# A change to a kernel

A Trainium2 kernel in raw Bass. Each change is traced through the code before it is run; then its result is given, and at the end why.

## The inputs

From the reference program:

~~~python
kernel_name = 'mk_gnn_preln_d2_gnn_r8_ef33e6'
~~~

The reference program's inputs, by name, type and shape:

~~~text
x: float32 [6250, 128]
src: int32 [206250]
dst: int32 [206250]
edge_weight: float32 [206250]
L0_gnn_W1: float32 [128, 128]
L0_gnn_b1: float32 [128]
L0_gnn_W2: float32 [128, 1]
L0_gnn_b2: float32 [1]
L0_gnn_W4: float32 [128, 128]
L0_gnn_b4: float32 [128]
L1_gnn_W1: float32 [128, 128]
L1_gnn_b1: float32 [128]
L1_gnn_gamma1: float32 [128]
L1_gnn_beta1: float32 [128]
L1_gnn_W2: float32 [128, 128]
L1_gnn_b2: float32 [128]
L1_gnn_gamma2: float32 [128]
L1_gnn_beta2: float32 [128]
~~~

## The kernel

This version passes the check below. Parts that the changes do not touch are left out, as marked.

~~~python
from contextlib import ExitStack
from functools import partial
import concourse.bass as bass
from concourse import mybir
F32, BF16, I32 = mybir.dt.float32, mybir.dt.bfloat16, mybir.dt.int32
ALU = mybir.AluOpType
ACT = mybir.ActivationFunctionType
AX = mybir.AxisListType
N = 6250
F = 128
E = 206250
P = 128
EPS = 1e-5
K = 8
GE = K * P
NG = -(-E // GE)
NG += NG % 2
assert NG % 4 == 2
NIT = NG // 2
NGP = NG + 2
EP = NGP * GE
GPP = 2
GROWS = NGP // GPP
U = 2
KU = K // U
TB = 4
NB = -(-(N + P) // (TB * P))
NT = NB * TB
NP = NT * P
NODE_TILES = -(-N // P)
QUADS = NG // 4
LAG = 4
XPARTS = (0, 4, 9, NB)
EARLY = QUADS - LAG
LATE = NODE_TILES - EARLY - 1
LAST = NODE_TILES - 1
OWN_STEPS = (6, 6, 7)
C_W, C_ONE, C_EW = F, F + 1, F + 2
AW = F + 3
NCH = NG * K
def ds(start, size):
    return bass.ds(start, size)
def build_program(nc, x, src, dst, ew, c, out):
    table0 = nc.dram_tensor("table0", (NP, 2 * F), F32).ap()
    pwin_d = nc.dram_tensor("pwin_d", (NP, 3 * F), BF16).ap()
    table1 = nc.dram_tensor("table1", (NODE_TILES * P, F), F32).ap()
    table2 = nc.dram_tensor("table2", (NODE_TILES * P, F), F32).ap()
    sums0 = nc.dram_tensor("sums0", (NP, AW), F32).ap()
    sums1 = nc.dram_tensor("sums1", (NP, F), F32).ap()
    sums2 = nc.dram_tensor("sums2", (NP, F), F32).ap()
    relp_d = nc.dram_tensor("relp_d", (EP,), F32).ap()
    relr_d = nc.dram_tensor("relr_d", (EP,), BF16).ap()
    base_d = nc.dram_tensor("base_d", (NGP,), F32).ap()
    fits_d = nc.dram_tensor("fits_d", (GROWS,), F32).ap()
    ctx = ExitStack()
    with ctx:
        def sb(name, shape, dt=F32):
            return ctx.enter_context(nc.sbuf_tensor(name, shape, dt))
        def pb(name, shape, dt=F32):
            return ctx.enter_context(nc.psum_tensor(name, shape, dt))
        def sem(name):
            return ctx.enter_context(nc.semaphore(name))
        X = sb("X", [P, NT, F])
        A = sb("A", [P, NT, AW])
        H = sb("H", [P, NT, F])
        Q = sb("Q", [P, NT, F])
        G = sb("G", [P, NT, F])
# ... lines 68 to 72 left out
        SP_E = GPP * GE
# ... lines 74 to 78 left out
        relr_all = a_f32[0:GROWS, SP_E:SP_E + SP_E // 2].bitcast(BF16)
        stats_x = a_f32[:, SP_E + SP_E // 2:SP_E + SP_E // 2 + NT * 6].rearrange("p (t c) -> p t c", c=6)
        ident = sb("ident", [P, P])
        iota_row = sb("iota_row", [P, P])
# ... lines 83 to 86 left out
        WG = [sb("WG1", [P, F]), sb("WG2", [P, F])]
        vec = {n: sb("v_" + n, [P, F]) for n in ("b1", "w2", "b4", "c1", "gm1", "bt1", "c2", "gm2", "bt2")}
        b2col = sb("b2col", [P, 1])
        basef = sb("basef", [GROWS, GPP])
# ... lines 91 to 104 left out
        hT = sb("hT", [P, TB, P])
        tst = [sb(f"tst{b}", [P, TB, F]) for b in range(2)]
        idx = [sb(f"idx{b}", [P, K], I32) for b in range(2)]
        relp = [sb(f"relp{b}", [P, K]) for b in range(2)]
# ... lines 109 to 119 left out
        V = [sb(f"V{b}", [P, K, AW]) for b in range(2)]
        R = [sb(f"R{b}", [P, AW]) for b in range(2)]
        pres = [diff, gated]
        pw3 = [oh[b][:, :, :].rearrange("p a b -> p (a b)").bitcast(BF16)[:, 0:TB * 3 * F]
               .rearrange("p (t c) -> p t c", t=TB) for b in range(2)]
        stage_a = [stage, eqm[:, 0:TB, :]]
# ... lines 126 to 151 left out
        psT_a = [psT, psE[0]]
        psP_a = [psO[:, 0:TB // 2, :].rearrange("p a (b f) -> p (a b) f", f=F),
                 psA[0][:, :].rearrange("p (t f) -> p t f", f=F)]
        psQ_a = [psO[:, TB // 2:TB, :].rearrange("p a (b f) -> p (a b) f", f=F),
                 psA[1][:, :].rearrange("p (t f) -> p t f", f=F)]
        ld_edge = sem("ld_edge")
        ld_x = [sem(f"ld_x{part}") for part in range(len(XPARTS) - 1)]
        ld_const = sem("ld_const")
        ld_h = sem("ld_h")
        iotas = sem("iotas")
        passed = sem("passed")
        ident_ready = sem("ident_ready")
        pro = sem("pro")
        flag_ready = sem("flag_ready")
        base_ready = sem("base_ready")
        base_stored = sem("base_stored")
        base_back = sem("base_back")
        rel_made = sem("rel_made")
        rel_stored = sem("rel_stored")
        zeros_ready = sem("zeros_ready")
        zeroed = sem("zeroed")
        tables_ready = [sem(f"tables_ready{n}") for n in range(3)]
        pass_done = [sem(f"pass_done{n}") for n in range(3)]
        out_stored = sem("out_stored")
        def node_sems(tag, names):
            return {n: sem(f"{n}_{tag}") for n in names.split()}
        turned = "stage_ready tr_done hT_ready mm_done out_done row_stored "
        nodes = [
            node_sems("a", "own stage_ready tr_done hT_ready p_mm q_mm pw1_made p_made pres_made q_out pool_own pw_made"),
            node_sems("b", "sums_back own var_ready sd_ready normed " + turned),
            node_sems("c", "sums_back own var_ready sd_ready normed " + turned),
            node_sems("d", "sums_back own var_ready sd_ready normed"),
        ]
        stat, sd, norm, rs = sem("stat"), sem("sd"), sem("norm"), sem("rs")
        h_stored = [sem("h_stored0"), sem("h_stored1")]
        p_stored = [sem("p_stored0"), sem("p_stored1")]
        win_stored = [sem("win_stored0"), sem("win_stored1")]
        def pass_sems(n):
            pairs = "idx_ready rel_ready oh_ready acc_done R_ready stored "
            pairs += "pwin_ready ohT_ready psE_ready psE_free z_ready" if n == 0 else "eq"
            s = {name: [sem(f"{name}{n}_{b}") for b in range(2)] for name in pairs.split()}
            s["rows_ready"] = [sem(f"rows_ready{n}_{u}") for u in range(2 * U)]
            s["rows_used"] = [sem(f"rows_used{n}_{u}") for u in range(2 * U)]
            if n == 0:
                s["gated"], s["sig"] = sem("gated0"), sem("sig0")
                s["g_z"], s["g_w"] = s["gated"], s["sig"]
            s["g_nodes"], s["g_edges"] = s["rel_ready"]
            s["g_rows"], s["g_sums"], s["g_put"] = s["rows_ready"][0:3]
            s["g_v"], s["g_new"], s["g_free"] = s["rows_used"][0:3]
            s["g_own"], s["g_mm"] = s["oh_ready"]
            return s
        passes = [pass_sems(n) for n in range(3)]
        tables = [table0, table1, table2]
        sums = [sums0, sums1, sums2]
        widths = [AW, F, F]
        def blk(t, i):
            return t[:, ds(i * TB, TB), :]
        def per_node(t, i):
            return t[:, ds(i * TB, TB)].unsqueeze(2).broadcast_to([P, TB, F])
        def per_feature(v):
            return v[:, :].unsqueeze(1).broadcast_to([P, TB, F])
        def rows_of(t, i):
            return t[ds(i * (TB * P), TB * P), :].rearrange("(t p) f -> p t f", p=P)
        def by_group(t):
            return t.rearrange("r (g e) -> r g e", g=GPP)
        def tile_of(t, i, q):
            return t[:, ds(i * TB + q, 1), 0:F].rearrange("p a f -> p (a f)")
        def all_rows(t):
            return t.rearrange("(t p) f -> p t f", p=P)
        def wait_apart(e, *waits):
            for semaphore, value in waits:
                e.wait_ge(semaphore, value)
            e.sem_inc(passed, 1)
        def is_windowed(e):
            e.wait_ge(flag_ready, 1)
            return e.value_load(flag[0:1, 0:1], min_val=0, max_val=1) > 0
        def tile_at(t, at, q):
            return t[:, ds(at + q, 1), 0:F].rearrange("p a f -> p (a f)")
        def in_quads(e, pair, tile_steps):
            def quad(q, steps):
                for r in range(2):
                    def step(u):
                        if 4 * r + u in steps:
                            steps[4 * r + u](q - LAG, 1, q - LAG)
                    pair(q * 2 + r, False, step)
            with e.Fori(0, LAG) as q:
                quad(q, {})
            with e.Fori(LAG, QUADS) as q:
                quad(q, tile_steps)
            with e.Fori(NIT - 1, NIT) as i:
                pair(i, True, lambda u: None)
        def first_node(e, g):
            return e.value_load(first_i[:, ds(g, 1)], min_val=0, max_val=N)
        block = ctx.enter_context(nc.Block())
        @block.sync
        def _(sp):
            def load_idx(s, g, b):
                sp.dma_start(idx[b][:, :], src[ds(g * GE, GE)].rearrange("(p j) -> p j", j=K)).then_inc(s["idx_ready"][b], 16)
            two = lambda a: a.rearrange("(g e) -> g e", e=GPP * GE)
            for part in range(len(XPARTS) - 1):
                at = slice(XPARTS[part] * TB, XPARTS[part + 1] * TB)
                sp.dma_start(X[:, at, :], all_rows(x)[:, at, :]).then_inc(ld_x[part], 16)
            sp.dma_start(dst_i, two(dst[0:EP])).then_inc(ld_edge, 16)
            sp.dma_start(nxt_i, two(dst[1:EP + 1])).then_inc(ld_edge, 16)
            for b in range(2):
                load_idx(passes[0], b, b)
            s = nodes[0]
            def store_h(i, b):
                wait_apart(sp, (s["stage_ready"], i + 1))
                sp.dma_start(rows_of(table0, i)[:, :, F:2 * F], stage_a[b][:, :, :]).then_inc(h_stored[b], 16)
            def store_window_parts(i, b):
                wait_apart(sp, (s["pw_made"], i + 3))
                sp.dma_start(rows_of(pwin_d, i), pw3[b]).then_inc(win_stored[b], 16)
            def store_pair(j, blocks=2, ahead=2, first=False):
                for b in range(blocks):
                    i = 2 * j + b
                    wait_apart(sp, (s["p_made"], i + 1))
                    sp.dma_start(rows_of(table0, i)[:, :, 0:F], tst[b][:, :, :]).then_inc(p_stored[b], 16)
                    if b < ahead:
                        store_h(i + 2, b)
                    if not (first and b == 0):
                        store_window_parts(i - 1, 1 - b)
            store_h(0, 0)
            store_h(1, 1)
            store_pair(0, first=True)
            store_pair(1)
            store_pair(2)
            sp.wait_ge(base_ready, 1)
            sp.dma_start(base_d.rearrange("(g e) -> g e", e=GPP), basef[:, :]).then_inc(base_stored, 16)
            sp.dma_start(fits_d.rearrange("(g e) -> g e", e=1), fits[:, :]).then_inc(base_stored, 16)
            sp.wait_ge(base_stored, 32)
            sp.dma_start(base_all, base_d.partition_broadcast(P)).then_inc(base_back, 16)
            sp.dma_start(slack[:, 0:GROWS], fits_d.rearrange("(a g) -> a g", a=1)).then_inc(base_back, 16)
            store_pair(3)
            sp.wait_ge(rel_made, 1)
            sp.dma_start(two(relp_d), relp_all).then_inc(rel_stored, 16)
            sp.dma_start(two(relr_d), relr_all).then_inc(rel_stored, 16)
            store_pair(4)
            store_pair(NB // 2 - 1, ahead=1)
            store_pair(NB // 2, blocks=1, ahead=0)
            for b in range(2):
                sp.wait_ge(h_stored[b], 16 * ((NB + 1 - b) // 2 + 1))
                sp.wait_ge(p_stored[b], 16 * ((NB + 1 - b) // 2 + 1))
            sp.sem_inc(tables_ready[0], 1)
            store_window_parts(NB - 1, 0)
            for b in range(2):
                sp.wait_ge(win_stored[b], 16 * ((NB + 1 - b) // 2 + 1))
            sp.wait_ge(rel_stored, 32)
            def load_rel(n, s, g, b):
                part = lambda a: a[ds(g * GE, GE)]
                if n == 0:
                    sp.dma_start(relr[b][:, :], part(relr_d).partition_broadcast(P)).then_inc(s["rel_ready"][b], 16)
                sp.dma_start(relp[b][:, :], part(relp_d).rearrange("(p j) -> p j", j=K)).then_inc(s["rel_ready"][b], 16)
                sp.dma_start(eww[b][:, :], part(ew).rearrange("(p j) -> p j", j=K)).then_inc(s["rel_ready"][b], 16)
            def load_pwin(s, first, b):
                sp.dma_start(pwin[b][:, :], pwin_d[ds(first, P), :]).then_inc(s["pwin_ready"][b], 16)
            def load_pair(n, i, before):
                s = passes[n]
                for b in range(2):
                    before(b)
                    g = 2 * i + (b + 2)
                    for u in (U * b, U * b + 1):
                        sp.wait_ge(s["rows_ready"][u], (i + 1) * 16 * KU)
                    load_idx(s, g, b)
                    wait_apart(sp, (s["oh_ready"][b], i + 2))
                    load_rel(n, s, g, b)
                    if n == 0:
                        first = first_node(sp, g)
                        wait_apart(sp, (s["psE_free"][1], 2 * i + (b + 2)))
                        load_pwin(s, first, b)
            def sums_in(n, t, m, k):
                tiles = sums[n][ds(t * P, m * P), :].rearrange("(t p) f -> p t f", p=P)
                sp.dma_start(A[:, ds(t, m), 0:widths[n]], tiles).then_inc(nodes[n + 1]["sums_back"], 16)
            def rows_out(n, t, m, k):
                s = nodes[n + 1]
                if n < 2:
                    wait_apart(sp, (s["out_done"], k + 2))
                    into = tables[n + 1][ds(t * P, m * P), :].rearrange("(t p) f -> p t f", p=P)
                    sp.dma_start(into, G[:, ds(t, m), :]).then_inc(s["row_stored"], 16)
                else:
                    wait_apart(sp, (s["normed"], k + 2))
                    into = out[ds(t * P, m * P), :].rearrange("(t p) f -> p t f", p=P)
                    sp.dma_start(into, H[:, ds(t, m), :]).then_inc(out_stored, 16)
            def last_rows_out(n, t, k):
                if n < 2:
                    rows_out(n, t, NODE_TILES - t, k)
                else:
                    m = NODE_TILES - 1 - t
                    if m:
                        rows_out(n, t, m, k)
                    sp.wait_ge(nodes[3]["normed"], k + 2)
                    sp.dma_start(out[(t + m) * P:N, :], H[0:N - (t + m) * P, t + m, :]).then_inc(out_stored, 16)
            windowed = is_windowed(sp)
            with sp.If(windowed):
                for n in range(3):
# ... lines 347 to 353 left out
                    if n == 0:
                        sp.dma_start(H[:, :, :], all_rows(table0)[:, :, F:2 * F]).then_inc(ld_h, 16)
                    if n:
                        sp.wait_ge(nodes[n]["row_stored"], 16 * (EARLY + 2))
                        sp.sem_inc(tables_ready[n], 1)
                    def quad(q, tile_in, tile_out):
                        def traffic(b):
                            if b == 0 and tile_in:
                                wait_apart(sp, (s["stored"][1], q * 32 - 16))
                                sums_in(n, q - LAG, 1, q - LAG)
                        def traffic2(b):
                            if b == 0 and tile_out:
                                rows_out(n, q - (LAG + 1), 1, q - (LAG + 1))
                        load_pair(n, q * 2, traffic)
                        load_pair(n, q * 2 + 1, traffic2)
                    with sp.Fori(0, LAG) as q:
                        quad(q, False, False)
                    with sp.Fori(LAG, LAG + 1) as q:
                        quad(q, True, False)
                    with sp.Fori(LAG + 1, QUADS) as q:
                        quad(q, True, True)
                    def last_traffic(b):
                        if b == 1:
                            rows_out(n, EARLY - 1, 1, EARLY - 1)
                            sp.wait_ge(s["stored"][1], 16 * NIT)
                            sums_in(n, EARLY, LATE, EARLY)
                    with sp.Fori(NIT - 1, NIT) as i:
                        load_pair(n, i, last_traffic)
                    for b in range(2):
# ... lines 383 to 392 left out
            with sp.Else():
                for b in range(2):
                    sp.wait_ge(passes[0]["idx_ready"][b], 16)
                sp.dma_start(H[:, :, :], all_rows(table0)[:, :, F:2 * F]).then_inc(ld_h, 16)
                sp.wait_ge(zeros_ready, 1)
                for n in range(3):
                    with sp.Fori(0, NB) as i:
                        part = sums[n][ds(i * (TB * P), TB * P), :].rearrange("(p r) c -> p (r c)", p=P)
                        sp.dma_start(part, zeros[:, 0:TB * widths[n]]).then_inc(zeroed, 16)
                sp.wait_ge(zeroed, 16 * 3 * NB)
                for n in range(3):
                    s = passes[n]
                    with sp.Fori(0, NCH) as k:
                        sp.wait_ge(s["g_free"], k + 1)
                        part = lambda a: a[ds(k * P, P)].rearrange("(p a) -> p a", a=1)
                        sp.dma_start(g_src, part(src)).then_inc(s["g_nodes"], 16)
                        sp.dma_start(g_dst, part(dst)).then_inc(s["g_nodes"], 16)
                        sp.dma_start(g_ew, part(ew)).then_inc(s["g_edges"], 16)
                        sp.dma_start(g_row, dst[ds(k * P, P)].partition_broadcast(P)).then_inc(s["g_edges"], 16)
                    sp.wait_ge(pass_done[n], 1)
                    with sp.Fori(0, NB - 1) as k:
                        sums_in(n, k * TB, TB, k)
                        rows_out(n, k * TB, TB, k)
                    sums_in(n, (NB - 1) * TB, TB, NB - 1)
                    last_rows_out(n, (NB - 1) * TB, NB - 1)
                    if n < 2:
                        sp.wait_ge(nodes[n + 1]["row_stored"], 16 * NB)
                        sp.sem_inc(tables_ready[n + 1], 1)
                sp.wait_ge(out_stored, 16 * NB)
        @block.gpsimd
        def _(pool):
            small_ok = dict(allow_small_or_imprecise_dtypes=True)
            pool.iota(iota_row[:, :], pattern=[[1, P]], base=0, channel_multiplier=0, **small_ok).then_inc(iotas, 1)
            pool.iota(iota_col[:, :], pattern=[[0, 1]], base=0, channel_multiplier=1, **small_ok).then_inc(iotas, 1)
            pool.iota(need[:, :], pattern=[[P, EARLY]], base=P, channel_multiplier=0, **small_ok).then_inc(iotas, 1)
            pool.iota(iota_dif[:, :], pattern=[[-1, P]], base=0, channel_multiplier=1, **small_ok).then_inc(iotas, 1)
            s = nodes[0]
            pool.sem_inc(s["pw_made"], 2)
            def split_pair(j, blocks=2):
                for b in range(blocks):
                    i = 2 * j + b
                    wait_apart(pool, (s["pres_made"], i + 3), (win_stored[b], 16 * j + 16))
                    pool.tensor_copy(pw3[b][:, :, F:2 * F], pres[b][:, :, :]).then_inc(s["pool_own"], 1)
                    wait_apart(pool, (s["pool_own"], i + 1))
                    pool.tensor_tensor(pw3[b][:, :, 2 * F:3 * F], pres[b][:, :, :], pw3[b][:, :, F:2 * F], ALU.subtract)\
                        .then_inc(s["pw_made"], 1)
            with pool.Fori(0, NB // 2) as j:
                split_pair(j)
            split_pair(NB // 2, 1)
            windowed = is_windowed(pool)
            for n in range(3):
                s = passes[n]
                width = 2 * F if n == 0 else F
                pool.wait_ge(tables_ready[n], 1)
                with pool.If(windowed):
                    with pool.Fori(0, NIT) as i:
                        for b in range(2):
                            for h in range(U):
                                u = U * b + h
                                wait_apart(pool, (s["idx_ready"][b], (i + 1) * 16), (s["rows_used"][u], i + 1))
                                for j in range(KU):
                                    pool.indirect_dma_start(
                                        out=rows[u][:, j, 0:width], out_offset=None, in_=tables[n],
                                        in_offset=bass.IndirectOffsetOnAxis(ap=idx[b][:, h * KU + j:h * KU + j + 1], axis=0),
                                    ).then_inc(s["rows_ready"][u], 16)
                with pool.Else():
                    with pool.Fori(0, NCH) as k:
                        wait_apart(pool, (s["g_nodes"], (k + 1) * 32))
                        pool.indirect_dma_start(
                            out=g_from[:, 0:width], out_offset=None, in_=tables[n],
                            in_offset=bass.IndirectOffsetOnAxis(ap=g_src, axis=0)).then_inc(s["g_rows"], 16)
                        if n == 0:
# ... lines 465 to 479 left out
        def _(act):
# ... lines 481 to 484 left out
            act.dma_start(WG[1][:, :], c["L1_gnn_W2"]).then_inc(ld_const, 16)
            act.dma_start(vec["w2"][:, :], c["L0_gnn_W2"].rearrange("f a -> (f a)").partition_broadcast(P)).then_inc(ld_const, 16)
            act.dma_start(b2col[:, :], c["L0_gnn_b2"].partition_broadcast(P)).then_inc(ld_const, 16)
            for v, name in (("b1", "L0_gnn_b1"), ("b4", "L0_gnn_b4"), ("c1", "L1_gnn_b1"), ("gm1", "L1_gnn_gamma1"),
                            ("bt1", "L1_gnn_beta1"), ("c2", "L1_gnn_b2"), ("gm2", "L1_gnn_gamma2"), ("bt2", "L1_gnn_beta2")):
                act.dma_start(vec[v][:, :], c[name].partition_broadcast(P)).then_inc(ld_const, 16)
            s = nodes[0]
            NH = NB // 2
            def deviations(part):
                lo, hi = XPARTS[part] * TB, XPARTS[part + 1] * TB
                act.wait_ge(stat, part + 1)
                act.activation(rstd[:, lo:hi], rstd[:, lo:hi], ACT.Sqrt).then_inc(sd, 1)
                act.wait_ge(rs, part + 1)
            def relu_a(j, i, b):
                act.wait_ge(s["tr_done"], i + 1)
                act.wait_ge(h_stored[b], 16 * j + 16)
                for t in range(TB):
                    at = ds(i * TB + t, 1)
                    done = act.activation(stage_a[b][:, t, :], tile_of(X, i, t), ACT.Relu, bias=nmr[:, at], scale=rstd[:, at])
                done.then_inc(s["stage_ready"], 1)
            def turned_a(i, b):
                act.wait_ge(s["tr_done"], i + 3)
                act.wait_ge(s["q_mm"], i + 1)
                act.activation(hT_a[b][:, :, :], psT_a[b][:, :, :], ACT.Copy).then_inc(s["hT_ready"], 1)
            def product_a(i, b):
                act.wait_ge(s["q_mm"], i + 3)
                act.activation(blk(Q, i), psQ_a[b], ACT.Copy).then_inc(s["q_out"], 1)
            def pair_a(j, blocks=2, relus=2, turns=2):
                for b in range(blocks):
                    i = 2 * j + b
                    if b < relus:
                        relu_a(j + 1, i + 2, b)
                    if b < turns:
                        turned_a(i + 1, 1 - b)
                    product_a(i, b)
            act.sem_inc(s["q_mm"], 2)
            act.sem_inc(s["tr_done"], 2)
            for b in range(2):
                act.sem_inc(h_stored[b], 16)
# ... lines 524 to 528 left out
            deviations(1)
            with act.Fori(1, 3) as j:
                pair_a(j)
            deviations(2)
            with act.Fori(3, NH - 1) as j:
                pair_a(j)
            pair_a(NH - 1, relus=1)
            pair_a(NH, blocks=1, relus=0, turns=0)
            act.wait_ge(ld_const, 16 * 12)
            def deviation(n, t, m, k):
                s = nodes[n + 1]
                act.wait_ge(s["var_ready"], k + 1)
                c = 2 if n == 0 else 1
                act.activation(sdev[:, 0:m, 0:c], var[:, 0:m, 0:c], ACT.Sqrt).then_inc(s["sd_ready"], 1)
            def relu(n, t, m, k):
                s = nodes[n + 1]
                act.wait_ge(s["normed"], k + 2)
                if n == 0:
                    for q in range(m):
                        done = act.activation(stage[:, q, :], tile_at(X, t, q), ACT.Relu, bias=nmrb[:, q:q + 1],
                                              scale=inv[:, q, 0:1])
                else:
                    done = act.activation(stage[:, 0:m, :], gated[:, 0:m, :], ACT.Relu)
                done.then_inc(s["stage_ready"], 1)
            def turned_rows(n, t, m, k):
                s = nodes[n + 1]
                act.wait_ge(s["tr_done"], k + 1)
                act.activation(hT[:, 0:m, :], psT[:, 0:m, :], ACT.Copy).then_inc(s["hT_ready"], 1)
            def act_pass(n, tile_steps):
                s = passes[n]
# ... lines 559 to 579 left out
                def store_window(i, b):
                    g = 2 * i + b
                    first = first_node(act, g)
                    act.wait_ge(s["acc_done"][b], i + 2)
                    act.wait_ge(s["stored"][b], (i + 1) * 16)
                    act.activation(R[b][:, 0:w], psA[b][:, 0:w], ACT.Copy).then_inc(s["R_ready"][b], 1)
                    act.wait_ge(s["R_ready"][b], i + 2)
                    act.wait_ge(s["stored"][1 - b], (i + (1 + b)) * 16)
                    act.dma_start(sums[n][ds(first, P), :], R[b][:, 0:w]).then_inc(s["stored"][b], 16)
# ... lines 589 to 622 left out
            with act.Else():
                for n in range(3):
                    s = passes[n]
                    if n == 0:
                        with act.Fori(0, NCH) as k:
                            act.wait_ge(s["g_z"], k + 1)
                            act.activation(g_v[:, C_W:C_W + 1], g_z, ACT.Sigmoid, bias=b2col[:, 0:1]).then_inc(s["g_w"], 1)
                    with act.Fori(0, NB) as k:
                        deviation(n, k * TB, TB, k)
                        if n < 2:
# ... lines 633 to 635 left out
        def _(pe):
            pe.wait_ge(ident_ready, 48)
            s = nodes[0]
            def turn_a(i, b):
                pe.wait_ge(s["stage_ready"], i + 1)
                pe.wait_ge(s["hT_ready"], i + 1)
                for t in range(TB):
                    done = pe.transpose(psT_a[b][:, t, :], stage_a[b][:, t, :], ident[:, :])
                done.then_inc(s["tr_done"], 1)
            def products_a(i, b):
                pe.wait_ge(s["hT_ready"], i + 3)
                pe.wait_ge(s["pres_made"], i + 1)
                for t in range(TB):
                    done = pe.matmul(psP_a[b][:, t, :], hT_a[b][:, t, :], W14[:, 0:F], start=True, stop=True)
                done.then_inc(s["p_mm"], 1)
                pe.wait_ge(s["q_out"], i + 1)
                for t in range(TB):
                    done = pe.matmul(psQ_a[b][:, t, :], hT_a[b][:, t, :], W14[:, F:2 * F], start=True, stop=True)
                done.then_inc(s["q_mm"], 1)
            for name in ("hT_ready", "pres_made", "q_out"):
                pe.sem_inc(s[name], 2)
            turn_a(0, 0)
            with pe.Fori(0, NB // 2) as j:
                for b in range(2):
                    turn_a(2 * j + b + 1, 1 - b)
                    products_a(2 * j + b, b)
            products_a(NB - 1, 0)
            pe.wait_ge(ld_const, 16 * 12)
            pe.wait_ge(s["pres_made"], NB + 2)
            pe.wait_ge(s["q_out"], NB + 2)
            def turn(n, t, m, k):
                s = nodes[n + 1]
                pe.wait_ge(s["stage_ready"], k + 1)
                for q in range(m):
                    done = pe.transpose(psT[:, q, :], stage[:, q, :], ident[:, :])
                done.then_inc(s["tr_done"], 1)
            def product(n, t, m, k):
                s = nodes[n + 1]
                pe.wait_ge(s["hT_ready"], k + 1)
                pe.wait_ge(s["out_done"], k + 1)
                for q in range(m):
                    done = pe.matmul(psO[:, q, 0:F], hT[:, q, :], WG[n][:, :], start=True, stop=True)
                done.then_inc(s["mm_done"], 1)
            def pe_pass(n, tile_steps):
# ... lines 680 to 686 left out
                def at_dst(i, b, h, back):
                    i = i + back
                    pe.wait_ge(s["ohT_ready"][b], i + 1)
                    pe.wait_ge(s["pwin_ready"][b], (i + 1) * 16)
                    pe.wait_ge(s["psE_free"][h], 2 * i + (b + 1))
                    for j in range(KU):
                        for part in range(3):
                            done = pe.matmul(psE[h][:, j, :], ohT[b][:, h * KU + j, :],
                                             pwin[b][:, part * F:(part + 1) * F],
                                             start=(part == 0), stop=(part == 2))
                    done.then_inc(s["psE_ready"][h], 1)
                def sum_unit(i, b, h):
                    u = U * b + h
                    if n == 0:
                        pe.wait_ge(s["rows_used"][u], i + 2)
                    else:
                        pe.wait_ge(s["rows_ready"][u], (i + 1) * 16 * KU)
                    for j in range(KU):
                        jj = h * KU + j
                        value = V[b][:, jj, 0:w] if n == 0 else rows[u][:, j, 0:F]
                        done = pe.matmul(psA[b][:, 0:w], oh[b][:, jj, :], value, start=(jj == 0), stop=False)
                    if n:
                        done.then_inc(s["rows_used"][u], 1)
# ... lines 710 to 734 left out
                        for step in steps.values():
                            step(n, *call)
            with pe.Else():
                for n in range(3):
                    s = passes[n]
                    w = widths[n]
                    with pe.Fori(0, NCH) as k:
                        pe.wait_ge(s["g_v"], k + 1)
                        pe.matmul(psA[0][:, 0:w], g_eq, g_v[:, 0:w], start=True, stop=True).then_inc(s["g_mm"], 1)
                    if n < 2:
                        with pe.Fori(0, NB) as k:
                            turn(n, k * TB, TB, k)
                            product(n, k * TB, TB, k)
        @block.vector
        def _(dve):
            for b in range(2):
                dve.memset(V[b][:, :, C_ONE:C_ONE + 1], 1.0)
            dve.wait_ge(iotas, 4)
            dve.tensor_scalar(below[:, :], iota_dif[:, :], 0.0, None, ALU.is_gt)
            s = nodes[0]
            def statistics(part):
                lo, hi = XPARTS[part], XPARTS[part + 1]
                dve.wait_ge(ld_x[part], 16)
                with dve.Fori(lo, hi) as i:
                    for q in range(TB):
                        done = dve.bn_stats(stats_x[:, ds(i * TB + q, 1), :].rearrange("p a c -> p (a c)"), tile_of(X, i, q))
                    done.then_inc(s["own"], 1)
                dve.wait_ge(s["own"], hi + part)
                for t in range(lo * TB, hi * TB):
                    done = dve.bn_aggr(mv[:, t, :], stats_x[:, t, :])
                done.then_inc(s["own"], 1)
                dve.wait_ge(s["own"], hi + part + 1)
                at = slice(lo * TB, hi * TB)
                dve.tensor_scalar(rstd[:, at].unsqueeze(2), mv[:, at, 1:2], EPS, None, ALU.add).then_inc(stat, 1)
                dve.wait_ge(sd, part + 1)
                dve.reciprocal(rstd[:, at], rstd[:, at]).then_inc(norm, 1)
                dve.wait_ge(norm, part + 1)
                dve.scalar_tensor_tensor(nmr[:, at].unsqueeze(2), mv[:, at, 0:1], -1.0, rstd[:, at].unsqueeze(2),
                                         ALU.mult, ALU.mult).then_inc(rs, 1)
            def rows_pair(j, blocks=2):
                for b in range(blocks):
                    i = 2 * j + b
                    dve.wait_ge(s["p_mm"], i + 1)
                    dve.wait_ge(win_stored[b], 16 * j + 16)
                    dve.tensor_copy(pw3[b][:, :, 0:F], psP_a[b]).then_inc(s["pw1_made"], 1)
                    dve.wait_ge(p_stored[b], 16 * j + 16)
                    dve.tensor_tensor(tst[b][:, :, :], psP_a[b], per_feature(vec["b1"]), ALU.subtract).then_inc(s["p_made"], 1)
                    dve.wait_ge(s["pw1_made"], i + 1)
                    dve.wait_ge(s["pw_made"], i + 1)
                    dve.tensor_tensor(pres[b][:, :, :], psP_a[b], pw3[b][:, :, 0:F], ALU.subtract).then_inc(s["pres_made"], 1)
            for b in range(2):
                dve.sem_inc(p_stored[b], 16)
                dve.sem_inc(win_stored[b], 16)
            statistics(0)
            dve.wait_ge(ld_const, 16 * 12)
            rows_pair(0)
            statistics(1)
            rows_pair(1)
            statistics(2)
            rows_pair(2)
            dve.wait_ge(ld_edge, 32)
            dve.tensor_copy(basef[:, :].unsqueeze(2), by_group(dst_i)[:, :, 0:1]).then_inc(pro, 1)
            dve.tensor_tensor(gap, nxt_i, dst_i, ALU.subtract).then_inc(pro, 1)
            dve.wait_ge(pro, 1)
            dve.tensor_tensor(span[:, :].unsqueeze(2), by_group(dst_i)[:, :, GE - 1:GE], basef[:, :].unsqueeze(2),
                              ALU.subtract).then_inc(pro, 1)
            dve.wait_ge(pro, 3)
            dve.tensor_reduce(small[:, 0:1], gap, AX.X, ALU.min).then_inc(pro, 1)
            dve.tensor_reduce(small[:, 1:2], span[:, :], AX.X, ALU.max).then_inc(pro, 1)
            dve.wait_ge(pro, 5)
            dve.tensor_scalar(small[:, 2:3], small[:, 1:2], -1.0, float(P - 1), ALU.mult, ALU.add).then_inc(pro, 1)
            dve.wait_ge(pro, 6)
            dve.tensor_tensor(fits[:, :], small[:, 2:3], small[:, 0:1], ALU.min).then_inc(base_ready, 1)
            rows_pair(3)
            for q in range(GPP):
                dve.tensor_scalar(by_group(relp_all)[:, q, :], by_group(dst_i)[:, q, :], basef[:, q:q + 1], None,
                                  ALU.subtract)
                done = dve.tensor_scalar(by_group(relr_all)[:, q, :].rearrange("r (j p) -> r p j", j=K),
                                         by_group(dst_i)[:, q, :].rearrange("r (p j) -> r p j", j=K),
                                         basef[:, q:q + 1], None, ALU.subtract)
            done.then_inc(rel_made, 1)
            with dve.Fori(4, NB // 2) as j:
                rows_pair(j)
            dve.memset(delta[:, 0:1], 0.0)
            dve.wait_ge(base_back, 32)
            dve.tensor_tensor(delta[:, 1:NGP], base_all[:, 1:NGP], base_all[:, 0:NGP - 1], ALU.subtract).then_inc(pro, 1)
            dve.tensor_copy(first_i[:, :], base_all[0:1, :])
            at = GROWS
            dve.tensor_tensor(slack[:, at:at + EARLY], base_all[0:1, 4 * (LAG - 1):4 * (QUADS - 1):4], need[:, :], ALU.subtract)
            at += EARLY
            dve.wait_ge(pro, 7)
            dve.tensor_scalar(slack[:, at:at + NG - 1], delta[0:1, 1:NG], -1.0, float(P), ALU.mult, ALU.add)
            at += NG - 1
            dve.tensor_scalar(slack[:, at:at + 1], base_all[0:1, 0:1], -1.0, None, ALU.mult)
            dve.tensor_scalar(slack[:, at + 1:at + 2], base_all[0:1, NG - 2:NG - 1], float(LAST * P), None,
                              ALU.subtract).then_inc(pro, 1)
            dve.wait_ge(pro, 8)
            dve.tensor_reduce(worst[:, :], slack, AX.X, ALU.min).then_inc(pro, 1)
            dve.wait_ge(pro, 9)
            dve.tensor_scalar(flag[:, :], worst[:, :], 0.0, None, ALU.is_ge).then_inc(flag_ready, 1)
            rows_pair(NB // 2, 1)
            def node_sums(n, t, m, k):
                s = nodes[n + 1]
                own = lambda step: (s["own"], k * OWN_STEPS[n] + step)
                these = ds(t, m)
                dve.wait_ge(s["sums_back"], 16 * k + 16)
                dve.wait_ge(s["normed"], k + 1)
                if n == 0:
                    dve.wait_ge(ld_h, 16)
                    dve.tensor_tensor(Q[:, these, :], Q[:, these, :], vec["b4"][:, :].unsqueeze(1).broadcast_to([P, m, F]),
                                      ALU.add).then_inc(s["own"], 1)
                    dve.wait_ge(*own(1))
                    for q in range(m):
                        sum_w, count = (A[:, ds(t + q, 1), c:c + 1].rearrange("p a f -> p (a f)") for c in (C_W, C_ONE))
                        dve.scalar_tensor_tensor(tile_at(H, t, q), tile_at(H, t, q), sum_w, tile_at(A, t, q),
                                                 ALU.mult, ALU.subtract)
                        done = dve.scalar_tensor_tensor(tile_at(Q, t, q), tile_at(Q, t, q), count, tile_at(X, t, q),
                                                        ALU.mult, ALU.add)
                    done.then_inc(s["own"], 1)
                    dve.wait_ge(*own(2))
                    dve.tensor_tensor(X[:, these, :], H[:, these, :], Q[:, these, :], ALU.add).then_inc(s["own"], 1)
                    into = X
                else:
                    dve.tensor_tensor(A[:, these, 0:F], A[:, these, 0:F], G[:, these, :], ALU.add).then_inc(s["own"], 1)
                    dve.wait_ge(*own(1))
                    for q in range(m):
                        done = dve.scalar_tensor_tensor(tile_at(H, t, q), tile_at(A, t, q), dinv[:, ds(t + q, 1)],
                                                        vec[f"c{n}"][:, :], ALU.mult, ALU.add)
                    done.then_inc(s["own"], 1)
                    into = H
                z = 1 if n == 0 else 0
                wait_apart(dve, own(2 + z))
                for q in range(m):
                    done = dve.bn_stats(stats[:, q, :], tile_at(into, t, q))
                done.then_inc(s["own"], 1)
                wait_apart(dve, own(3 + z))
                for q in range(m):
                    done = dve.bn_aggr(mvb[:, q, :], stats[:, q, :])
                done.then_inc(s["own"], 1)
                dve.wait_ge(*own(4 + z))
                if n == 0:
                    dve.tensor_scalar(var[:, 0:m, 1:2], A[:, these, C_EW:C_EW + 1], 1.0, None, ALU.add)
                dve.tensor_scalar(var[:, 0:m, 0:1], mvb[:, 0:m, 1:2], EPS, None, ALU.add).then_inc(s["var_ready"], 1)
            def node_norm(n, t, m, k):
# ... lines 879 to 889 left out
                for q in range(m):
                    done = dve.scalar_tensor_tensor(diff[:, q, :], tile_at(H, t, q), mvb[:, q, 0:1], vec[f"gm{n}"][:, :],
                                                    ALU.subtract, ALU.mult)
                done.then_inc(s["own"], 1)
                dve.wait_ge(*own(6))
                for q in range(m):
                    done = dve.scalar_tensor_tensor(gated[:, q, :], diff[:, q, :], inv[:, q, 0:1], vec[f"bt{n}"][:, :],
                                                    ALU.mult, ALU.add)
                if n == 1:
# ... lines 899 to 903 left out
            def node_scale(n, t, m, k):
                s = nodes[n + 1]
                dve.wait_ge(s["mm_done"], k + 1)
                dve.tensor_tensor(G[:, ds(t, m), :], psO[:, 0:m, 0:F],
                                  dinv[:, ds(t, m)].unsqueeze(2).broadcast_to([P, m, F]), ALU.mult).then_inc(s["out_done"], 1)
# ... lines 909 to 912 left out
            def dve_pass(n, tile_steps):
# ... lines 914 to 920 left out
                def one_hot_rows(i, b, back):
                    i = i + back
                    dve.wait_ge(s["rel_ready"][b], (i + 1) * 48)
                    dve.tensor_scalar(ohT[b][:, :, :], relr[b][:, :].rearrange("p (j e) -> p j e", j=K),
                                      iota_col[:, 0:1], None, ALU.is_equal).then_inc(s["ohT_ready"][b], 1)
# ... lines 926 to 943 left out
                def gate_sums(i, b, h):
                    u = U * b + h
                    dve.wait_ge(s["psE_ready"][h], 2 * i + (b + 1))
                    dve.wait_ge(s["rows_ready"][u], (i + 1) * 16 * KU)
                    dve.tensor_tensor(diff[:, :, :], psE[h][:, :, :], rows[u][:, :, 0:F], ALU.subtract)\
                       .then_inc(s["psE_free"][h], 1)
                    dve.wait_ge(s["psE_free"][h], 2 * i + (b + 2))
                    dve.scalar_tensor_tensor(gated[:, :, :], diff[:, :, :], 0.0, per_feature(vec["w2"]),
                                             ALU.max, ALU.mult).then_inc(s["gated"], 1)
                    dve.wait_ge(s["gated"], 4 * i + (2 * b + h + 1))
                    dve.wait_ge(s["sig"], 4 * i + (2 * b + h + 1))
                    dve.tensor_reduce(z[h][:, :], gated[:, :, :], AX.X, ALU.add).then_inc(s["z_ready"][h], 1)
# ... lines 956 to 987 left out
            with dve.Else():
                dve.wait_ge(tables_ready[0], 1)
                dve.memset(zeros, 0.0).then_inc(zeros_ready, 1)
                for n in range(3):
                    s = passes[n]
                    w = widths[n]
                    OWN = 8 if n == 0 else 4
                    gathers = 2 if n == 0 else 1
                    dve.sem_inc(s["g_free"], 1)
                    with dve.Fori(0, NCH) as k:
                        own = lambda m: dve.wait_ge(s["g_own"], k * OWN + m)
                        dve.wait_ge(s["g_nodes"], (k + 1) * 32)
# ... lines 1000 to 1010 left out
                        if n == 0:
                            dve.tensor_tensor(diff[:, 0, :], g_to[:, 0:F], g_from[:, 0:F], ALU.subtract).then_inc(s["g_own"], 1)
                            own(5)
                            dve.tensor_tensor(diff[:, 1, :], diff[:, 0, :], vec["b1"][:, :], ALU.add).then_inc(s["g_own"], 1)
                            own(6)
                            dve.scalar_tensor_tensor(gated[:, 0, :], diff[:, 1, :], 0.0, vec["w2"][:, :], ALU.max, ALU.mult)\
                               .then_inc(s["g_own"], 1)
                            own(7)
# ... lines 1019 to 1028 left out
                        dve.tensor_tensor(g_new[:, 0:w], psA[0][:, 0:w], g_acc[:, 0:w], ALU.add).then_inc(s["g_new"], 1)
                    with dve.Fori(0, NB) as k:
                        node_sums(n, k * TB, TB, k)
                        node_norm(n, k * TB, TB, k)
                        if n < 2:
                            node_scale(n, k * TB, TB, k)
_WEIGHTS = ["L0_gnn_W1", "L0_gnn_b1", "L0_gnn_W2", "L0_gnn_b2", "L0_gnn_W4", "L0_gnn_b4", "L1_gnn_W1", "L1_gnn_b1",
            "L1_gnn_gamma1", "L1_gnn_beta1", "L1_gnn_W2", "L1_gnn_b2", "L1_gnn_gamma2", "L1_gnn_beta2"]
def kernel(**inputs):
    import numpy as np
    import concourse.bacc as bacc
    from concourse.bass_utils import run_bass_kernel_spmd
    def padded(a, n, value):
        out = np.full((n,) + a.shape[1:], value, a.dtype)
        out[:a.shape[0]] = a
        return out
# ... lines 1045 to 1055 left out
    for name, a in arrays.items():
        args[name] = nc.dram_tensor(f"in_{name}", a.shape, mybir.dt.from_np(a.dtype), kind="ExternalInput").ap()
    out = nc.dram_tensor("out_x", (N, F), F32, kind="ExternalOutput").ap()
# ... lines 1059 to 1062 left out
~~~

## The check

Each version is built for the chip and then run in the instruction-level simulator with its race detector on. The run must end, and the outputs must be finite and agree with the reference within bounds. A version can fail by a data race, a semaphore race, a deadlock, NaN or inf, wrong values, a read of memory that it has not written, or a refusal by the build. The simulator fills memory that was never written with NaN and refuses most reads of bytes that still belong to an earlier tile.

## Change 1, to the kernel above

~~~diff
--- before.py
+++ after.py
@@ -177,7 +177,7 @@
             return {n: sem(f"{n}_{tag}") for n in names.split()}
         turned = "stage_ready tr_done hT_ready mm_done out_done row_stored "
         nodes = [
-            node_sems("a", "own stage_ready tr_done hT_ready p_mm q_mm pw1_made p_made pres_made q_out pool_own pw_made"),
+            node_sems("a", "own stage_ready tr_done hT_ready p_mm q_mm pw1_made p_made pres_made q_out pool_own pw_made last_pw_made"),
             node_sems("b", "sums_back own var_ready sd_ready normed " + turned),
             node_sems("c", "sums_back own var_ready sd_ready normed " + turned),
             node_sems("d", "sums_back own var_ready sd_ready normed"),
@@ -265,12 +265,12 @@
             def store_pair(j, blocks=2, ahead=2, first=False):
                 for b in range(blocks):
                     i = 2 * j + b
-                    wait_apart(sp, (s["p_made"], i + 1))
-                    sp.dma_start(rows_of(table0, i)[:, :, 0:F], tst[b][:, :, :]).then_inc(p_stored[b], 16)
                     if b < ahead:
                         store_h(i + 2, b)
                     if not (first and b == 0):
                         store_window_parts(i - 1, 1 - b)
+                    wait_apart(sp, (s["p_made"], i + 1))
+                    sp.dma_start(rows_of(table0, i)[:, :, 0:F], tst[b][:, :, :]).then_inc(p_stored[b], 16)
             store_h(0, 0)
             store_h(1, 1)
             store_pair(0, first=True)
@@ -293,7 +293,8 @@
                 sp.wait_ge(h_stored[b], 16 * ((NB + 1 - b) // 2 + 1))
                 sp.wait_ge(p_stored[b], 16 * ((NB + 1 - b) // 2 + 1))
             sp.sem_inc(tables_ready[0], 1)
-            store_window_parts(NB - 1, 0)
+            sp.wait_ge(s["last_pw_made"], 1)
+            sp.dma_start(rows_of(pwin_d, NB - 1), pw3[0]).then_inc(win_stored[0], 16)
             for b in range(2):
                 sp.wait_ge(win_stored[b], 16 * ((NB + 1 - b) // 2 + 1))
             sp.wait_ge(rel_stored, 32)
@@ -428,8 +429,8 @@
             pool.iota(iota_dif[:, :], pattern=[[-1, P]], base=0, channel_multiplier=1, **small_ok).then_inc(iotas, 1)
             s = nodes[0]
             pool.sem_inc(s["pw_made"], 2)
-            def split_pair(j, blocks=2):
-                for b in range(blocks):
+            def split_pair(j):
+                for b in range(2):
                     i = 2 * j + b
                     wait_apart(pool, (s["pres_made"], i + 3), (win_stored[b], 16 * j + 16))
                     pool.tensor_copy(pw3[b][:, :, F:2 * F], pres[b][:, :, :]).then_inc(s["pool_own"], 1)
@@ -438,7 +439,6 @@
                         .then_inc(s["pw_made"], 1)
             with pool.Fori(0, NB // 2) as j:
                 split_pair(j)
-            split_pair(NB // 2, 1)
             windowed = is_windowed(pool)
             for n in range(3):
                 s = passes[n]
@@ -755,15 +755,14 @@
             def statistics(part):
                 lo, hi = XPARTS[part], XPARTS[part + 1]
                 dve.wait_ge(ld_x[part], 16)
-                with dve.Fori(lo, hi) as i:
-                    for q in range(TB):
-                        done = dve.bn_stats(stats_x[:, ds(i * TB + q, 1), :].rearrange("p a c -> p (a c)"), tile_of(X, i, q))
-                    done.then_inc(s["own"], 1)
-                dve.wait_ge(s["own"], hi + part)
+                for t in range(lo * TB, hi * TB):
+                    done = dve.bn_stats(stats_x[:, t, :], X[:, t, :])
+                done.then_inc(s["own"], 1)
+                dve.wait_ge(s["own"], 2 * part + 1)
                 for t in range(lo * TB, hi * TB):
                     done = dve.bn_aggr(mv[:, t, :], stats_x[:, t, :])
                 done.then_inc(s["own"], 1)
-                dve.wait_ge(s["own"], hi + part + 1)
+                dve.wait_ge(s["own"], 2 * part + 2)
                 at = slice(lo * TB, hi * TB)
                 dve.tensor_scalar(rstd[:, at].unsqueeze(2), mv[:, at, 1:2], EPS, None, ALU.add).then_inc(stat, 1)
                 dve.wait_ge(sd, part + 1)
@@ -775,10 +774,10 @@
                 for b in range(blocks):
                     i = 2 * j + b
                     dve.wait_ge(s["p_mm"], i + 1)
+                    dve.wait_ge(p_stored[b], 16 * j + 16)
+                    dve.tensor_tensor(tst[b][:, :, :], psP_a[b], per_feature(vec["b1"]), ALU.subtract).then_inc(s["p_made"], 1)
                     dve.wait_ge(win_stored[b], 16 * j + 16)
                     dve.tensor_copy(pw3[b][:, :, 0:F], psP_a[b]).then_inc(s["pw1_made"], 1)
-                    dve.wait_ge(p_stored[b], 16 * j + 16)
-                    dve.tensor_tensor(tst[b][:, :, :], psP_a[b], per_feature(vec["b1"]), ALU.subtract).then_inc(s["p_made"], 1)
                     dve.wait_ge(s["pw1_made"], i + 1)
                     dve.wait_ge(s["pw_made"], i + 1)
                     dve.tensor_tensor(pres[b][:, :, :], psP_a[b], pw3[b][:, :, 0:F], ALU.subtract).then_inc(s["pres_made"], 1)
@@ -813,8 +812,7 @@
                                          by_group(dst_i)[:, q, :].rearrange("r (p j) -> r p j", j=K),
                                          basef[:, q:q + 1], None, ALU.subtract)
             done.then_inc(rel_made, 1)
-            with dve.Fori(4, NB // 2) as j:
-                rows_pair(j)
+            rows_pair(4)
             dve.memset(delta[:, 0:1], 0.0)
             dve.wait_ge(base_back, 32)
             dve.tensor_tensor(delta[:, 1:NGP], base_all[:, 1:NGP], base_all[:, 0:NGP - 1], ALU.subtract).then_inc(pro, 1)
@@ -832,7 +830,13 @@
             dve.tensor_reduce(worst[:, :], slack, AX.X, ALU.min).then_inc(pro, 1)
             dve.wait_ge(pro, 9)
             dve.tensor_scalar(flag[:, :], worst[:, :], 0.0, None, ALU.is_ge).then_inc(flag_ready, 1)
+            rows_pair(5)
             rows_pair(NB // 2, 1)
+            dve.wait_ge(s["pres_made"], NB + 2)
+            dve.tensor_copy(pw3[0][:, :, F:2 * F], pres[0][:, :, :]).then_inc(s["own"], 1)
+            dve.wait_ge(s["own"], 2 * (len(XPARTS) - 1) + 1)
+            dve.tensor_tensor(pw3[0][:, :, 2 * F:3 * F], pres[0][:, :, :], pw3[0][:, :, F:2 * F], ALU.subtract)\
+               .then_inc(s["last_pw_made"], 1)
             def node_sums(n, t, m, k):
                 s = nodes[n + 1]
                 own = lambda step: (s["own"], k * OWN_STEPS[n] + step)
~~~

### Trace

1. The hunks, in order.
 - `nodes[0]` gains semaphore `last_pw_made`.
 - `store_pair` on SP: `store_h(i + 2)` and `store_window_parts(i - 1)` now come before the `p_made` wait and the `tst[b]` store.
 - SP tail: `store_window_parts(NB - 1, 0)` becomes a wait on `last_pw_made` and a store of `pw3[0]`.
 - Pool: `split_pair` loses its `blocks` argument, and the call for block 12 goes.
 - DVE `statistics`: a static loop over tiles, and `own` rises by 2 per part.
 - `rows_pair`: the `tst[b]` write moves ahead of the `pw3[b]` copy.
 - The `Fori(4, NB // 2)` becomes `rows_pair(4)`, with `rows_pair(5)` after the flag.
 - DVE makes the last two parts of `pw3[0]` itself from `pres[0]`.

2. Constants: NB = ceil(6378/512) = 13, NB//2 = 6, NT = 52, XPARTS = (0,4,9,13). Block 12 is the only odd one out and uses b = 0. The printed semaphores add up to 151 with the new one, under the 256 on the core, of which some are reserved.

3. `own` in `statistics`. Part 0 gives 1, then 2, and the waits ask for 1 and 2. Part 1 waits for 3 and 4, part 2 for 5 and 6. The tail copy gives 7, and `2 * (len(XPARTS) - 1) + 1` is 7. Only DVE increments `nodes[0]["own"]` in the printed lines. `X[:, t, :]` and `stats_x[:, t, :]` are [P,128] and [P,6], the same bytes as before, and t covers 0–15, 16–35, 36–51. The counts agree.

4. Can the new SP order close a cycle at the start? SP at block 0 asks `stage_ready >= 3`, which is `relu_a` of block 2. That needs `tr_done >= 3` (turn 0, over a preset of 2) and `h_stored[0] >= 32` (preset plus `store_h(0)`). Neither needs a stored p. Then p0 is stored on `p_made >= 1`. At b = 1, h3 needs turn 1 and h1. w0 needs `pw_made >= 3`: Pool's block 0, after `pres_made >= 3`. DVE's block 0 waits for presets (`p_stored[0] >= 16`, `win_stored[0] >= 16`, `pw_made >= 1`), `p_mm` and `pw1_made` of its own copy, so it moves. ACT lines 524 to 528 are left out; the printed `pair_a(j)` calls start at j = 1 after `deviations(1)`.

5. Pair 1. SP runs h4, w1, p2, h5, w2, p3. h4 needs relu 4, so it needs ACT past `deviations(1)`. DVE reaches `statistics(1)` right after `rows_pair(0)`, which SP does not hold up. DVE block 2 needs `p_stored[0] >= 32` (p0) and `win_stored[0] >= 32` (w0), both issued earlier. Block 3 needs `p_stored[1] >= 32` (p1) and `win_stored[1] >= 32` (w1). Since w1 now precedes p2 on SP and needs only `pw_made >= 4`, nothing returns to block 3.

6. The dangerous middle: `deviations(2)` sits behind ACT's `pair_a(2)`, and DVE's `statistics(2)` sits before `rows_pair(2)`. ACT must get through relu 7, which needs `h_stored[1] >= 64`: preset, h1, h3, h5. SP issues h5 before w2 and p3, and before it p2 wants `p_made >= 3`, from `rows_pair(1)`, which is earlier than `statistics(2)`. `product_a(5)` needs PE's products 5, with `pres_made >= 6`: preset 2 plus blocks 0 to 3. Those come from `rows_pair(0)` and `rows_pair(1)`. SP then does h6, w3 and stops at `p_made >= 5` until `rows_pair(2)`; h7 stands behind that. Who wants h7 meanwhile? Relu 9, with `h_stored[1] >= 80`, which is after `deviations(2)`. The loop does not close.

7. Pairs 2 and 3. Block 4 asks p2 and w2; block 5 asks p3 and w3, and w3 is ahead of p4. Block 6 asks `p_stored[0] >= 64` (p4) and `win_stored[0] >= 64` (w4, after h7, whose relu was done in `pair_a(2)`). Before block 7's w5 SP waits `base_ready`, which DVE signals ahead of `rows_pair(3)`, and h8, whose relu needs turn 6 and `h_stored[0] >= 80` (h6). Turn 6 needs `hT_ready >= 7`, copy 4. PE's products 6 and 7 need `pres_made >= 7` and 8, which blocks 4 and 5 supply.

8. Pairs 4 and 5. `rel_made` is signalled after `rows_pair(3)`, so SP enters `store_pair(4)`: h10, w7, p8, h11, w8, p9. Block 8 needs p6 and w6; block 9 needs p7 and w7. DVE then waits `base_back >= 32`, issued by SP before `store_pair(3)`, so the flag does not depend on pair 5. SP blocks at p10 until `rows_pair(5)`, which DVE reaches without SP's help beyond h12, w9. h12 needs relu 12: `h_stored[0] >= 112` is preset plus h0 to h10, and turn 10, which needs products 8 (`pres_made >= 9`). Block 10 takes p8, w8; block 11 takes p9, w9.

9. Last block. SP: w10 (`pw_made >= 13`), p11, w11 (`pw_made >= 14`), then `p_made >= 13`. Pool's `Fori(0, 6)` makes blocks 0 to 11, so `pw_made` ends at 14, and no remaining wait asks 15. Block 12 on DVE waits `p_stored[0] >= 112` (p10), `win_stored[0] >= 112` (w0 to w10, six stores), `pw1_made >= 13`, `pw_made >= 13`. Final waits: `win_stored[0] >= 128` is preset plus seven stores, `win_stored[1] >= 112` is preset plus six. Both are met exactly.

10. Does DVE's write of `pw3[0][:, :, F:2F]` meet a pending access? The w10 read is closed by `win_stored[0] >= 112`, and Pool's block 10 accesses by `pw_made >= 13`. Pool may still run block 11, on `pw3[1]` and `pres[1]`. The read of `pres[0]` follows `pres_made >= 15`, the full 2 + 13. The subtract follows `own >= 7`. The Trainium skill's VectorE page warns that the pipeline drain does not make a same-engine read-after-write safe; both reads here carry a semaphore.

11. Does the last store see all three parts? Part 0's copy was waited for through `pw1_made >= 13`; part 1 through `own >= 7`; part 2 carries `last_pw_made`. The store is complete. Operands are SBUF on a DVE copy with cast to bf16 and a two-input subtract, start partition 0 throughout, so neither the quadrant rule nor PSUM is touched. The arithmetic is what Pool did.

12. `rows_pair` reorder and PSUM. PE overwrites `psP_a[b]` after `pres_made >= i + 1`, signalled by the last of the three DVE reads. The `tst` read is now first; VectorE's queue is strict FIFO per the skill, and the `pw1_made` wait, on a later op than it, comes before the final read. `tst[b]` is still guarded by `p_stored[b]`, and `pw3[b]` by `win_stored[b]`.

13. Pool now reaches the gathers without having done block 12. Could a gather land on bytes of DVE's tail? It waits `tables_ready[0]`, then writes `rows[u]`; the definition of `rows` is left out. `gate_sums` reads `rows[u]` while writing `diff`, and `sum_unit` uses `oh` beside `rows` or `V`, so `rows` sharing `pres[0]` or `pw3[0]` is incompatible with the printed use. Later DVE writes to `oh[0]` against the w12 read: `one_hot_rows` waits `rel_ready`, loaded by SP after the `win_stored` waits. The one-hot writer itself is left out; that store was already SP's last, before and after the change.

14. Forecast: no cycle, miscount or unordered access appears in the printed lines. The riskiest new access is DVE's write and SP's store of `pw3[0]` for block 12, closed by `dve.wait_ge(win_stored[b], 16 * j + 16)` at 112 and by `sp.wait_ge(s["last_pw_made"], 1)`. The residual risk is a cycle through ACT's left-out opening lines. The version should pass.

Verdict before the run: it passes the check (chance of passing: 90 in 100).

### Result

The version passed the check.

## Why change 1 passed

A near version failed with a semaphore race:

~~~text
SemaphoreRace: DVE (I-5080) increments semaphore 136:pw_made_a from 14 to 15 and is not ordered after SP (I-177)'s wait for it >= 14, which can be met by Pool (I-1621) (incremented it to 14) and also by this update: on hardware the wait may pass after either.
~~~

From that version to this one:

~~~diff
--- before.py
+++ after.py
@@ -178,5 +178,5 @@
         turned = "stage_ready tr_done hT_ready mm_done out_done row_stored "
         nodes = [
-            node_sems("a", "own stage_ready tr_done hT_ready p_mm q_mm pw1_made p_made pres_made q_out pool_own pw_made"),
+            node_sems("a", "own stage_ready tr_done hT_ready p_mm q_mm pw1_made p_made pres_made q_out pool_own pw_made last_pw_made"),
             node_sems("b", "sums_back own var_ready sd_ready normed " + turned),
             node_sems("c", "sums_back own var_ready sd_ready normed " + turned),
@@ -294,5 +294,6 @@
                 sp.wait_ge(p_stored[b], 16 * ((NB + 1 - b) // 2 + 1))
             sp.sem_inc(tables_ready[0], 1)
-            store_window_parts(NB - 1, 0)
+            sp.wait_ge(s["last_pw_made"], 1)
+            sp.dma_start(rows_of(pwin_d, NB - 1), pw3[0]).then_inc(win_stored[0], 16)
             for b in range(2):
                 sp.wait_ge(win_stored[b], 16 * ((NB + 1 - b) // 2 + 1))
@@ -836,5 +837,5 @@
             dve.wait_ge(s["own"], 2 * (len(XPARTS) - 1) + 1)
             dve.tensor_tensor(pw3[0][:, :, 2 * F:3 * F], pres[0][:, :, :], pw3[0][:, :, F:2 * F], ALU.subtract)\
-               .then_inc(s["pw_made"], 1)
+               .then_inc(s["last_pw_made"], 1)
             def node_sums(n, t, m, k):
                 s = nodes[n + 1]
~~~

The riskiest spot is the hand-over of block 12's window parts from Pool to DVE. SP's store of block 11 waits `pw_made >= 14`, and Pool's loop over blocks 0 to 11 brings `pw_made` from its preset of 2 to 14. DVE's last parts of block 12 wait for `pw_made` to reach only 13, so Pool may still be working on block 11 while DVE makes the last parts.

In the near version DVE's closing subtract did `.then_inc(s["pw_made"], 1)`. The message names exactly that: DVE increments from 14 to 15, unordered after SP's wait for 14, which Pool's increment or this one can meet. If DVE came first, its increment would make 14, and SP could store `pw3[1]` before Pool had finished it (not run).

Here the subtract does `.then_inc(s["last_pw_made"], 1)`, and SP does `sp.wait_ge(s["last_pw_made"], 1)` before storing `pw3[0]`. Each semaphore then has one incrementing engine, so 14 can only mean Pool's block 11. The deciding rule, that no increment ordered neither after a wait nor after the increments it counts may be able to meet that wait, is what the message applies; the counts come from the code. DVE's own read-after-write is closed by the wait for `own` at 7.

The trace in hindsight. The forecast was right. Steps 9 to 11 carry it: `pw_made` ends at 14, DVE's tail starts on 13, and `last_pw_made` covers the final subtract. The gap is that step 10 notes that Pool may still run block 11, yet never asks whether DVE's new increment could meet SP's wait for 14; the separate semaphore is credited only with completing block 12's store. Steps 4 to 8 close the reordered waits by correct counts, and the run settles the doubt about a cycle through ACT's left-out opening lines. Step 13 rests partly on left-out lines, the definition of `rows`, the one-hot writer and SP's first `load_rel` calls; the simulator shows no race there, which settles nothing about the chip.

To carry over. When the last item of a counted sequence moves to another engine, check whether its increment can arrive before the old engine's last one and so meet an earlier item's wait on the same semaphore. Matching final totals do not show this.
